# A change to a kernel

A Trainium2 kernel in raw Bass. Each change is traced through the code before it is run; then its result is given, and at the end why.

## The inputs

From the reference program:

~~~python
kernel_name = 'mk_dlrm_tower_d1_rec_r8_f508f8'
~~~

The reference program's inputs, by name, type and shape:

~~~text
r_dense_features: float32 [512, 128]
ids: int32 [512, 26]
tbl_0: float32 [12500, 128]
tbl_1: float32 [1000, 128]
tbl_2: float32 [12500, 128]
tbl_3: float32 [125000, 128]
tbl_4: float32 [12500, 128]
tbl_5: float32 [12500, 128]
tbl_6: float32 [12500, 128]
tbl_7: float32 [1000, 128]
tbl_8: float32 [12500, 128]
tbl_9: float32 [1250, 128]
tbl_10: float32 [1000, 128]
tbl_11: float32 [12500, 128]
tbl_12: float32 [12500, 128]
tbl_13: float32 [1000, 128]
tbl_14: float32 [1000, 128]
tbl_15: float32 [1000, 128]
tbl_16: float32 [1250, 128]
tbl_17: float32 [1000, 128]
tbl_18: float32 [1250, 128]
tbl_19: float32 [12500, 128]
tbl_20: float32 [1000, 128]
tbl_21: float32 [1000, 128]
tbl_22: float32 [1250, 128]
tbl_23: float32 [1000, 128]
tbl_24: float32 [1000, 128]
tbl_25: float32 [1000, 128]
W_top1: float32 [607, 512]
b_top1: float32 [512]
W_top2: float32 [512, 256]
b_top2: float32 [256]
W_top3: float32 [256, 1]
~~~

## The kernel

This version passes the check below.

~~~python
import concourse.bass as bass
from concourse import mybir
from contextlib import ExitStack
P = 128
BATCH = 512
TILES = BATCH // P
DIM = 128
TABLES = 26
FEATURES = TABLES + 1
H1, H2 = 512, 256
ROWS = [12500, 1000, 12500, 125000, 12500, 12500, 12500, 1000, 12500, 1250, 1000, 12500, 12500,
        1000, 1000, 1000, 1250, 1000, 1250, 12500, 1000, 1000, 1250, 1000, 1000, 1000]
ONEHOT = [15, 20, 21, 22, 23, 24, 25]
OH_PARTS = 125
KEPT_RUNS = [(16, 1, 0), (21, 6, 1)]
MAX_CHUNKS = 10
PIECE = MAX_CHUNKS // 2
RAW_SLOTS = 3
PIECE_SLOTS = 2
PAIR_LOADS_PER_PIECE = 4
OH_SLOTS = 4
GROUPS = [[17, 18, 19, 20], [12, 13, 14, 15], [8, 9, 10, 11], [4, 5, 6, 7], [0, 1, 2, 3]]
GPT = len(GROUPS)
GATHER_SLOTS = 3
SPG = 4
QUAD = 32
MOVING = FEATURES + 1
QUARTERS = 4
QG = P // SPG // QUARTERS
QCOLS = P // QUARTERS
GSTRIDE = 128
KT = (FEATURES + 3) // 4
ET_SLOTS = TILES - 1
NK = [min(KT, FEATURES - KT * q) for q in range(4)]
BIAS_ROW = 3 * QUAD + FEATURES
DENSE2 = DIM + FEATURES * TABLES // 2
def chunks(i):
    return ROWS[ONEHOT[i]] // OH_PARTS
def pair_row(g):
    return DIM + g * TABLES - g * (g - 1) // 2
def build(nc, dense, ids, tables, w1, b1, w2, b2, w3, out):
    fp32, f32r, i32 = mybir.dt.float32, mybir.dt.float32r, mybir.dt.int32
    ALU, ACT = mybir.AluOpType, mybir.ActivationFunctionType
    NOH = len(ONEHOT)
    PIECES = 2 * NOH
    NGROUPS = GPT * TILES
    first_chunk = [sum(chunks(j) for j in range(i)) for i in range(NOH + 1)]
    ctx = ExitStack()
    with ctx:
        def sb(name, shape, dt=fp32):
            return ctx.enter_context(nc.sbuf_tensor(name, shape, dt))
        def ps(name, shape, dt=fp32):
            return ctx.enter_context(nc.psum_tensor(name, shape, dt))
        def sem(name):
            return ctx.enter_context(nc.semaphore(name))
        ident = sb("ident", [P, P])
        ids_i = sb("ids_i", [P, TILES, TABLES], i32)
        ids_f = sb("ids_f", [P, TILES, TABLES])
        ids_bc = sb("ids_bc", [P, 2, BATCH], mybir.dt.float16)
        rowid = {c: sb(f"rowid{c}", [P, c]) for c in sorted({chunks(i) for i in range(NOH)})}
        dense_sb = sb("dense_sb", [P, TILES, DIM])
        gathered = sb("gathered", [P, GATHER_SLOTS, 4, DIM])
        et_hi = sb("et_hi", [P, ET_SLOTS, P * QUAD], f32r)
        et_lo = sb("et_lo", [P, ET_SLOTS, P * MOVING], f32r)
        keep_hi = sb("keep_hi", [P, NOH, P], f32r)
        keep_lo = sb("keep_lo", [P, NOH, P], f32r)
        tab_raw = sb("tab_raw", [P, RAW_SLOTS, PIECE * DIM])
        tab_hi = sb("tab_hi", [P, PIECE_SLOTS, PIECE * DIM], f32r)
        tab_lo = sb("tab_lo", [P, PIECE_SLOTS, PIECE * DIM], f32r)
        onehot = sb("onehot", [P, OH_SLOTS, BATCH], f32r)
        dense_hi = sb("dense_hi", [P, 2, P], f32r)
        dense_lo = sb("dense_lo", [P, 2, P], f32r)
        w_raw = sb("w_raw", [P, KT, H1])
        w_mask = sb("w_mask", [P, KT])
        w1_hi = sb("w1_hi", [P, KT + 1, H1], f32r)
        w1_lo = sb("w1_lo", [P, KT + 1, H1], f32r)
        w2_hi = sb("w2_hi", [P, H1 // P, H2], f32r)
        w2_lo = sb("w2_lo", [P, H1 // P, H2], f32r)
        w3_bc = sb("w3_bc", [P, H2])
        g_raw = sb("g_raw", [P, 2, KT, QCOLS])
        g_hi = sb("g_hi", [P, KT, P], f32r)
        g_lo = sb("g_lo", [P, KT, P], f32r)
        h1_sb = sb("h1_sb", [P, H1])
        h1t_hi = sb("h1t_hi", [P, H1 // P, P], f32r)
        h1t_lo = sb("h1t_lo", [P, H1 // P, P], f32r)
        y = sb("y", [P, TILES])
        gram_ps = ps("gram_ps", [P, 4 * 512])
        trans_ps = ps("trans_ps", [P, 2, 512])
        mlp_ps = ps("mlp_ps", [P, H1])
        misc_ps = ps("misc_ps", [P, 512])
        ids_in = sem("ids_in")
        dense_in = sem("dense_in")
        tab_in = [sem(f"tab_in{s}") for s in range(RAW_SLOTS)]
        above_in = sem("above_in")
        below_in = sem("below_in")
        w1_dense_in = sem("w1_dense_in")
        w2_in = sem("w2_in")
        small_in = sem("small_in")
        gather_in = [sem(f"gather_in{s}") for s in range(GATHER_SLOTS)]
        ident_zero = sem("ident_zero")
        pool_consts = sem("pool_consts")
        dve_consts = sem("dve_consts")
        ids_f_ready = sem("ids_f_ready")
        ids_ps_ready = sem("ids_ps_ready")
        ids_bc_ready = sem("ids_bc_ready")
        tab_hi_ready = sem("tab_hi_ready")
        tab_lo_ready = sem("tab_lo_ready")
        onehot_ready = sem("onehot_ready")
        chunk_done = sem("chunk_done")
        oh_done = sem("oh_done")
        oh_copied = sem("oh_copied")
        kept_hi_back = sem("kept_hi_back")
        kept_lo_back = sem("kept_lo_back")
        w_sum_ready = sem("w_sum_ready")
        w_hi_ready = sem("w_hi_ready")
        w_lo_ready = sem("w_lo_ready")
        trans_ready = sem("trans_ready")
        trans_hi_done = sem("trans_hi_done")
        trans_lo_done = sem("trans_lo_done")
        gram_ready = sem("gram_ready")
        moved_act = sem("moved_act")
        moved_dve = sem("moved_dve")
        g_hi_ready = sem("g_hi_ready")
        g_lo_ready = sem("g_lo_ready")
        h1_ready = sem("h1_ready")
        h1_relu = sem("h1_relu")
        h1t_ready = sem("h1t_ready")
        h1t_hi_ready = sem("h1t_hi_ready")
        h1t_lo_ready = sem("h1t_lo_ready")
        h2_ready = sem("h2_ready")
        y_ready = sem("y_ready")
        y_out = sem("y_out")
        def f32(ap):
            return ap.bitcast(fp32)
        def et_cols(et, t, f0, n):
            return et[:, t % ET_SLOTS, :].rearrange("p (n f) -> p f n", n=P)[:, f0:f0 + n, :]
        def et_feature(et, f):
            return et[:, :, :].rearrange("p t (n f) -> p t n f", n=P)[:, :, :, f]
        def et_stationary(t, j):
            return et_hi[:, t % ET_SLOTS, j * P:(j + 1) * P]
        def gram_block(s, q, nk, u):
            v = gram_ps[QUAD * s:QUAD * s + FEATURES, (u % 2) * QG * GSTRIDE:(u % 2 + 1) * QG * GSTRIDE]
            v = v.rearrange("p (j c) -> p c j", c=GSTRIDE)
            c0 = s * MOVING + KT * q
            return v[:, c0:c0 + nk, :]
        def g_block(s, q, nk, u):
            v = g_raw[QUAD * q:QUAD * q + FEATURES, u % 2, 0:nk, :].rearrange("p k (j s) -> p k s j", s=SPG)
            return v[:, :, s, :]
        def quarter(g, u):
            return g[:, :, u * QCOLS:(u + 1) * QCOLS]
        w1_dense_a = h1_sb[:, :]
        w1_dense_b = tab_raw[:, RAW_SLOTS - 1, 0:H1]
        b2_row = tab_raw[0:1, 0, 0:H2]
        ones_row = tab_raw[0:1, 1, 0:P]
        above_loads, below_loads = [], []
        for f in range(FEATURES - 1):
            q, k = divmod(f + 1, KT)
            r = pair_row(f) - k
            above_loads.append((w_raw[QUAD * q + f::QUAD, :, :],
                                w1[r:r + (4 - q) * KT, :].rearrange("(a k) n -> a k n", k=KT)))
        for g in range(FEATURES - 1):
            q, k = divmod(g, KT)
            below_loads.append((w_raw[QUAD * q + g + 1:QUAD * q + FEATURES, k, :],
                                w1[pair_row(g):pair_row(g) + FEATURES - 1 - g, :]))
        below_loads.append((w_raw[BIAS_ROW:BIAS_ROW + 1, KT - 1, :], b1.rearrange("(a n) -> a n", a=1)))
        STAGES = ["dense"] + list(range(KT)) + ["w2"]
        w2_raw = w_raw[:, 0:2, :].rearrange("p a n -> p (a n)").rearrange("p (c n) -> p c n", n=H2)
        block = ctx.enter_context(nc.Block())
        @block.sync
        def _(sp):
            sp.dma_start(ids_i[:, :, :], ids.rearrange("(p t) s -> p t s", t=TILES)).then_inc(ids_in, 16)
            def load_piece(n):
                i, h = n // 2, n % 2
                c = chunks(i) // 2
                if n >= RAW_SLOTS:
                    sp.wait_ge(tab_lo_ready, n - RAW_SLOTS + 1)
                src = tables[ONEHOT[i]].rearrange("(p c) d -> p (c d)", p=OH_PARTS)
                src = src[:, h * c * DIM:(h + 1) * c * DIM]
                sp.dma_start(tab_raw[0:OH_PARTS, n % RAW_SLOTS, 0:c * DIM], src).then_inc(tab_in[n % RAW_SLOTS], 16)
            load_piece(0)
            sp.dma_start(w1_dense_a, w1[0:DIM, :]).then_inc(w1_dense_in, 16)
            sp.dma_start(w1_dense_b, w1[DENSE2:DENSE2 + DIM, :]).then_inc(w1_dense_in, 16)
            load_piece(1)
            sp.dma_start(dense_sb[:, :, :], dense.rearrange("(p t) d -> p t d", t=TILES)).then_inc(dense_in, 16)
            sp.dma_start(w3_bc[:, :], w3.rearrange("a b -> (a b)").partition_broadcast(P)).then_inc(small_in, 16)
            sp.wait_ge(w_sum_ready, 1)
            load_piece(2)
            sp.wait_ge(dve_consts, 1)
            def load_pairs(a, b):
                for n in range(a, min(b, len(above_loads) + len(below_loads))):
                    if n < len(above_loads):
                        sp.dma_start(*above_loads[n]).then_inc(above_in, 16)
                    else:
                        if n == len(above_loads):
                            sp.wait_ge(above_in, 16 * n)
                        sp.dma_start(*below_loads[n - len(above_loads)]).then_inc(below_in, 16)
            for n in range(RAW_SLOTS, PIECES):
                a = (n - RAW_SLOTS) * PAIR_LOADS_PER_PIECE
                load_pairs(a, a + PAIR_LOADS_PER_PIECE)
                load_piece(n)
            load_pairs(a + PAIR_LOADS_PER_PIECE, len(above_loads) + len(below_loads))
            sp.wait_ge(tab_lo_ready, PIECES)
            sp.dma_start(b2_row, b2.rearrange("(a n) -> a n", a=1)).then_inc(small_in, 16)
            sp.wait_ge(w_lo_ready, STAGES.index(1) + 1)
            sp.dma_start(w2_raw, w2.rearrange("(c p) n -> p c n", p=P)).then_inc(w2_in, 16)
            sp.wait_ge(y_ready, TILES)
            sp.dma_start(out.rearrange("(p t) a -> p (t a)", t=TILES), y[:, :]).then_inc(y_out, 16)
            sp.wait_ge(y_out, 16)
        @block.gpsimd
        def _(pool):
            pool.memset(ident[:, :], 0.0).then_inc(ident_zero, 1)
            pool.memset(g_raw[:, :, KT - 1, :], 0.0).then_inc(ident_zero, 1)
            for c, r in rowid.items():
                pool.iota(r[:, :], pattern=[[1, c]], base=0, channel_multiplier=c,
                          allow_small_or_imprecise_dtypes=True).then_inc(pool_consts, 1)
            pool.memset(w_mask[:, :], 2.0).then_inc(ident_zero, 1)
            pool.wait_ge(ident_zero, 3)
            pool.affine_select(out=ident[:, :], in_=ident[:, :], compare_op=ALU.not_equal, fill=1.0, base=0,
                               pattern=[[-1, P]], channel_multiplier=1).then_inc(pool_consts, 1)
            pool.affine_select(out=g_raw[:, :, KT - 1, :], in_=g_raw[:, :, KT - 1, :], compare_op=ALU.not_equal,
                               fill=0.5, base=-BIAS_ROW, pattern=[[0, 2], [0, QCOLS]], channel_multiplier=1)\
                .then_inc(pool_consts, 1)
            for q in range(4):
                m = w_mask[:, 0:NK[q]]
                if q > 0:
                    pool.wait_ge(pool_consts, len(rowid) + 2 + q)
                pool.affine_select(out=m, in_=m, compare_op=ALU.not_equal, fill=0.0, base=-(QUAD + KT) * q,
                                   pattern=[[-1, NK[q]]], channel_multiplier=1).then_inc(pool_consts, 1)
            pool.wait_ge(ids_in, 16)
            for n in range(NGROUPS):
                t, fs = n // GPT, GROUPS[n % GPT]
                if n >= GATHER_SLOTS:
                    pool.wait_ge(trans_ready, n - GATHER_SLOTS + 1)
                for f in fs:
                    if f > 0:
                        pool.indirect_dma_start(
                            out=gathered[:, n % GATHER_SLOTS, f - fs[0], :], out_offset=None, in_=tables[f - 1],
                            in_offset=bass.IndirectOffsetOnAxis(ap=ids_i[:, t, f - 1:f], axis=0),
                        ).then_inc(gather_in[n % GATHER_SLOTS], 16)
        CONSTS = len(rowid) + 2 + 4
        gather_need, gather_count = [], [0] * GATHER_SLOTS
        for n in range(NGROUPS):
            gather_count[n % GATHER_SLOTS] += 16 * sum(f > 0 for f in GROUPS[n % GPT])
            gather_need.append(gather_count[n % GATHER_SLOTS])
        order = [("weights", "dense")]
        n, clock = 0, 9.0
        for piece in range(2 * NOH):
            if piece % 2 == 0 and piece // 2 + 1 < NOH:
                order.append(("ids", piece // 2 + 1))
            order.append(("piece", piece))
            clock += 2.2
            if clock > 4 + 4.2 * (n + 1):
                order.append(("group", n))
                n, clock = n + 1, clock + 0.6
            if piece >= 2 * NOH - 2:
                a = 4 * (piece - 2 * NOH + 2)
                order += [("weights", k) for k in range(a, min(a + 4, KT))]
        def groups(upto):
            nonlocal n
            order.extend(("group", m) for m in range(n, upto))
            n = max(n, upto)
        def grams(t, *us):
            order.extend(("gram", t, u) for u in us)
        groups(8)
        grams(0, 0, 1)
        groups(9)
        grams(0, 2, 3)
        order += [("weights", "w2"), ("kept",)]
        groups(10)
        order += [("mlp1", 0)]
        grams(1, 0)
        order += [("h1t", 0)]
        grams(1, 1, 2, 3)
        groups(12)
        order += [("mlp2", 0), ("mlp1", 1), ("group", 12), ("h1t", 1), ("group", 13), ("mlp2", 1), ("group", 14)]
        n = 15
        grams(2, 0, 1, 2, 3)
        groups(16)
        order += [("mlp1", 2)]
        groups(17)
        order += [("h1t", 2)]
        groups(18)
        order += [("mlp2", 2)]
        groups(20)
        grams(3, 0, 1, 2, 3)
        order += [("mlp1", 3), ("h1t", 3), ("mlp2", 3)]
        @block.tensor
        def _(pe):
            def broadcast_ids(i):
                if i == 0:
                    pe.wait_ge(ids_f_ready, 1)
                    pe.wait_ge(pool_consts, CONSTS)
                else:
                    pe.wait_ge(ids_bc_ready, i)
                for t in range(TILES):
                    s = ONEHOT[i]
                    last = nc.tensor.transpose(misc_ps[:, t * P:(t + 1) * P],
                                               ids_f[:, t, s:s + 1].broadcast_to([P, P]), ident[:, :])
                last.then_inc(ids_ps_ready, 1)
            def piece(n):
                i, h = n // 2, n % 2
                C = chunks(i)
                bank = (i % 2) * 1024
                if h == 0 and i >= 2:
                    pe.wait_ge(oh_copied, i - 1)
                pe.wait_ge(tab_lo_ready, n + 1)
                for c in range(h * C // 2, (h + 1) * C // 2):
                    x = first_chunk[i] + c
                    pe.wait_ge(onehot_ready, x + 1)
                    cc = c - h * C // 2
                    for part, src in enumerate((tab_hi, tab_lo)):
                        last = nc.tensor.matmul(gram_ps[:, bank + part * 512:bank + (part + 1) * 512],
                                                src[0:OH_PARTS, n % PIECE_SLOTS, cc * DIM:(cc + 1) * DIM],
                                                onehot[0:OH_PARTS, x % OH_SLOTS, :],
                                                start=(c == 0), stop=(c == C - 1))
                    last.then_inc(chunk_done, 1)
            def group(n):
                t, fs = n // GPT, GROUPS[n % GPT]
                if n == 0:
                    pe.wait_ge(dense_in, 16)
                if n >= 2:
                    pe.wait_ge(trans_lo_done, n - 1)
                pe.wait_ge(gather_in[n % GATHER_SLOTS], gather_need[n])
                for a, f in enumerate(fs):
                    src = gathered[:, n % GATHER_SLOTS, a, :] if f > 0 else dense_sb[:, t, :]
                    last = nc.tensor.transpose(trans_ps[:, n % 2, a * P:(a + 1) * P], src, ident[:, :])
                last.then_inc(trans_ready, 1)
            def gram(t, u):
                if (t, u) == (0, 0):
                    pe.wait_ge(oh_copied, NOH)
                    pe.wait_ge(dve_consts, 2)
                elif QUARTERS * t + u >= 2:
                    pe.wait_ge(moved_act, QUARTERS * t + u - 1)
                    pe.wait_ge(moved_dve, QUARTERS * t + u - 1)
                if u == 0:
                    pe.wait_ge(trans_lo_done, GPT * (t + 1))
                if t == TILES - 1 and u == 0:
                    pe.wait_ge(kept_hi_back, 1)
                    pe.wait_ge(kept_lo_back, 1)
                for jj in range(QG):
                    j = u * QG + jj
                    a = (u % 2) * QG * GSTRIDE + jj * GSTRIDE
                    dst = gram_ps[:, a:a + SPG * MOVING]
                    his = et_stationary(t, j).rearrange("p (s f) -> p s f", f=QUAD)[:, :, 0:MOVING]
                    los = et_lo[:, t % ET_SLOTS, j * SPG * MOVING:(j + 1) * SPG * MOVING]
                    nc.tensor.matmul(dst.rearrange("p (s f) -> p s f", f=MOVING), et_stationary(t, j), his,
                                     start=True, stop=False)
                    last = nc.tensor.matmul(dst, et_stationary(t, j), los, start=False, stop=True)
                last.then_inc(gram_ready, 1)
            def mlp1(t):
                if t == 0:
                    pe.wait_ge(w_lo_ready, KT + 1)
                else:
                    pe.wait_ge(y_ready, t)
                parts = [(dense_hi[:, t % 2, :], dense_lo[:, t % 2, :], KT)]
                parts += [(g_hi[:, k, :], g_lo[:, k, :], k) for k in range(KT)]
                for n, (hi, lo, k) in enumerate(parts):
                    if n == 1:
                        pe.wait_ge(g_lo_ready, QUARTERS * (t + 1))
                    nc.tensor.matmul(mlp_ps[:, :], hi, w1_hi[:, k, :], start=(n == 0), stop=False)
                    nc.tensor.matmul(mlp_ps[:, :], hi, w1_lo[:, k, :], start=False, stop=False)
                    last = nc.tensor.matmul(mlp_ps[:, :], lo, w1_hi[:, k, :], start=False, stop=(n == KT))
                last.then_inc(h1_ready, 1)
            def h1t(t):
                if t == 0:
                    pe.wait_ge(ids_bc_ready, NOH)
                else:
                    pe.wait_ge(h1t_lo_ready, t)
                pe.wait_ge(h1_relu, t + 1)
                for c in range(H1 // P):
                    last = nc.tensor.transpose(misc_ps[:, c * P:(c + 1) * P], h1_sb[:, c * P:(c + 1) * P], ident[:, :])
                last.then_inc(h1t_ready, 1)
            def mlp2(t):
                if t == 0:
                    pe.wait_ge(small_in, 32)
                    pe.wait_ge(dve_consts, 4)
                    pe.wait_ge(w_lo_ready, len(STAGES))
                h2_ps = mlp_ps[:, 0:H2]
                nc.tensor.matmul(h2_ps, ones_row, b2_row, start=True, stop=False)
                pe.wait_ge(h1t_lo_ready, t + 1)
                for c in range(H1 // P):
                    nc.tensor.matmul(h2_ps, h1t_hi[:, c, :], w2_hi[:, c, :], start=False, stop=False)
                    nc.tensor.matmul(h2_ps, h1t_hi[:, c, :], w2_lo[:, c, :], start=False, stop=False)
                    last = nc.tensor.matmul(h2_ps, h1t_lo[:, c, :], w2_hi[:, c, :], start=False,
                                            stop=(c == H1 // P - 1))
                last.then_inc(h2_ready, 1)
            steps = {"ids": broadcast_ids, "piece": piece, "group": group, "gram": gram, "mlp1": mlp1,
                     "h1t": h1t, "mlp2": mlp2}
            broadcast_ids(0)
            for kind, *at in order:
                if kind in steps:
                    steps[kind](*at)
        @block.scalar
        def _(act):
            def broadcast_ids(i):
                act.wait_ge(ids_ps_ready, i + 1)
                if i >= 2:
                    act.wait_ge(onehot_ready, first_chunk[i - 1])
                nc.scalar.activation(ids_bc[:, i % 2, :], misc_ps[:, :], ACT.Copy).then_inc(ids_bc_ready, 1)
            def split_piece(n):
                c = chunks(n // 2) // 2
                act.wait_ge(tab_in[n % RAW_SLOTS], 16 * (n // RAW_SLOTS + 1))
                if n >= PIECE_SLOTS:
                    m = n - PIECE_SLOTS
                    act.wait_ge(chunk_done, first_chunk[m // 2] + (m % 2 + 1) * chunks(m // 2) // 2)
                nc.scalar.activation(tab_hi[0:OH_PARTS, n % PIECE_SLOTS, 0:c * DIM],
                                     tab_raw[0:OH_PARTS, n % RAW_SLOTS, 0:c * DIM], ACT.Copy)\
                  .then_inc(tab_hi_ready, 1)
            def copy_onehot(i):
                f = ONEHOT[i] + 1
                act.wait_ge(chunk_done, first_chunk[i + 1])
                for n, (et, keep, scale) in enumerate(((et_hi, keep_hi, 0.5), (et_lo, keep_lo, 1.0))):
                    bank = gram_ps[:, (i % 2) * 1024 + n * 512:(i % 2) * 1024 + (n + 1) * 512]
                    nc.scalar.activation(et_feature(et, f),
                                         bank[:, 0:ET_SLOTS * P].rearrange("p (t n) -> p t n", n=P), ACT.Copy,
                                         scale=scale)
                    last = nc.scalar.activation(keep[:, i, :], bank[:, ET_SLOTS * P:], ACT.Copy, scale=scale)
                last.then_inc(oh_copied, 1)
            def piece(n):
                if n + 1 < PIECES:
                    split_piece(n + 1)
                if n % 2 == 1:
                    copy_onehot(n // 2)
            def group(n):
                t, fs = n // GPT, GROUPS[n % GPT]
                act.wait_ge(trans_ready, n + 1)
                if fs[0] == 0:
                    if t >= 2:
                        act.wait_ge(h1_ready, t - 1)
                    nc.scalar.activation(dense_hi[:, t % 2, :], trans_ps[:, n % 2, 0:P], ACT.Copy)
                nc.scalar.activation(et_cols(et_hi, t, fs[0], len(fs)),
                                     trans_ps[:, n % 2, 0:len(fs) * P].rearrange("p (f n) -> p f n", n=P), ACT.Copy,
                                     scale=0.5).then_inc(trans_hi_done, 1)
            def weights(w):
                if w == "dense":
                    act.wait_ge(w_sum_ready, 1)
                    src, dst, scale = w1_dense_a, w1_hi[:, KT, :], 1.0
                elif w == "w2":
                    act.wait_ge(w2_in, 16)
                    src, dst, scale = w2_raw, w2_hi[:, :, :], 1.0
                else:
                    act.wait_ge(pool_consts, CONSTS)
                    act.wait_ge(below_in, 16 * len(below_loads))
                    src, dst, scale = w_raw[:, w, :], w1_hi[:, w, :], w_mask[:, w:w + 1]
                nc.scalar.activation(dst, src, ACT.Copy, scale=scale).then_inc(w_hi_ready, 1)
            def gram(t, u):
                x = QUARTERS * t + u
                act.wait_ge(gram_ready, x + 1)
                if x == 0:
                    act.wait_ge(dve_consts, 3)
                elif x >= 2:
                    act.wait_ge(g_lo_ready, x - 1)
                for s in (0, 1):
                    for q in range(4):
                        last = nc.scalar.activation(g_block(s, q, NK[q], u), gram_block(s, q, NK[q], u), ACT.Copy)
                last.then_inc(moved_act, 1)
                if x == 0:
                    act.wait_ge(pool_consts, CONSTS)
                if u == 0 and t > 0:
                    act.wait_ge(h1_ready, t)
                act.wait_ge(moved_act, x + 1)
                act.wait_ge(moved_dve, x + 1)
                nc.scalar.activation(quarter(g_hi, u), g_raw[:, u % 2, :, :], ACT.Copy).then_inc(g_hi_ready, 1)
            def mlp1(t):
                if t == 0:
                    act.wait_ge(w_lo_ready, 1)
                else:
                    act.wait_ge(h1t_ready, t)
                act.wait_ge(h1_ready, t + 1)
                nc.scalar.activation(h1_sb[:, :], mlp_ps[:, :], ACT.Relu).then_inc(h1_relu, 1)
            def h1t(t):
                act.wait_ge(h1t_ready, t + 1)
                if t > 0:
                    act.wait_ge(h2_ready, t)
                nc.scalar.activation(h1t_hi[:, :, :], misc_ps[:, :].rearrange("p (c n) -> p c n", n=P), ACT.Copy)\
                  .then_inc(h1t_hi_ready, 1)
            def kept():
                act.wait_ge(gram_ready, 2)
                for f0, n, i0 in KEPT_RUNS:
                    last = nc.scalar.activation(et_cols(et_hi, TILES - 1, f0, n), f32(keep_hi[:, i0:i0 + n, :]),
                                                ACT.Copy)
                last.then_inc(kept_hi_back, 1)
            steps = {"ids": broadcast_ids, "piece": piece, "group": group, "weights": weights, "gram": gram,
                     "mlp1": mlp1, "h1t": h1t, "kept": kept}
            broadcast_ids(0)
            split_piece(0)
            for kind, *at in order:
                if kind in steps:
                    steps[kind](*at)
        @block.vector
        def _(dve):
            def split_piece(n):
                c = chunks(n // 2) // 2
                dve.wait_ge(tab_hi_ready, n + 1)
                nc.vector.tensor_tensor(tab_lo[0:OH_PARTS, n % PIECE_SLOTS, 0:c * DIM],
                                        tab_raw[0:OH_PARTS, n % RAW_SLOTS, 0:c * DIM],
                                        f32(tab_hi[0:OH_PARTS, n % PIECE_SLOTS, 0:c * DIM]), ALU.subtract)\
                  .then_inc(tab_lo_ready, 1)
            def onehots(i, h):
                if h == 0:
                    dve.wait_ge(ids_bc_ready, i + 1)
                C = chunks(i)
                for c in range(h * C // 2, (h + 1) * C // 2):
                    x = first_chunk[i] + c
                    if x >= OH_SLOTS:
                        dve.wait_ge(chunk_done, x - OH_SLOTS + 1)
                    nc.vector.tensor_scalar(onehot[0:OH_PARTS, x % OH_SLOTS, :], ids_bc[0:OH_PARTS, i % 2, :],
                                            rowid[C][0:OH_PARTS, c:c + 1], None, ALU.is_equal)\
                      .then_inc(onehot_ready, 1)
            def piece(n):
                if n + 1 < PIECES:
                    split_piece(n + 1)
                    onehots((n + 1) // 2, (n + 1) % 2)
            def group(n):
                t, fs = n // GPT, GROUPS[n % GPT]
                dve.wait_ge(trans_hi_done, n + 1)
                if fs[0] == 0:
                    if t >= 2:
                        dve.wait_ge(h1_ready, t - 1)
                    nc.vector.tensor_tensor(dense_lo[:, t % 2, :], trans_ps[:, n % 2, 0:P],
                                            f32(dense_hi[:, t % 2, :]), ALU.subtract)
                nc.vector.scalar_tensor_tensor(
                    out=et_cols(et_lo, t, fs[0], len(fs)), in0=f32(et_cols(et_hi, t, fs[0], len(fs))), scalar=-2.0,
                    in1=trans_ps[:, n % 2, 0:len(fs) * P].rearrange("p (f n) -> p f n", n=P),
                    op0=ALU.mult, op1=ALU.add).then_inc(trans_lo_done, 1)
            def weights(w):
                if w == "dense":
                    dve.wait_ge(w1_dense_in, 32)
                    nc.vector.tensor_tensor(w1_dense_a, w1_dense_a, w1_dense_b, ALU.add).then_inc(w_sum_ready, 1)
                    src, hi, lo, scale = w1_dense_a, w1_hi[:, KT, :], w1_lo[:, KT, :], 1.0
                elif w == "w2":
                    src, hi, lo, scale = w2_raw, w2_hi[:, :, :], w2_lo[:, :, :], 1.0
                else:
                    src, hi, lo, scale = w_raw[:, w, :], w1_hi[:, w, :], w1_lo[:, w, :], w_mask[:, w:w + 1]
                dve.wait_ge(w_hi_ready, STAGES.index(w) + 1)
                nc.vector.scalar_tensor_tensor(out=lo, in0=src, scalar=scale, in1=f32(hi), op0=ALU.mult,
                                               op1=ALU.subtract).then_inc(w_lo_ready, 1)
            def gram(t, u):
                x = QUARTERS * t + u
                dve.wait_ge(gram_ready, x + 1)
                if x >= 2:
                    dve.wait_ge(g_hi_ready, x - 1)
                for s in (2, 3):
                    for q in range(4):
                        last = nc.vector.tensor_copy(g_block(s, q, NK[q], u), gram_block(s, q, NK[q], u))
                last.then_inc(moved_dve, 1)
                if u == 0 and t > 0:
                    dve.wait_ge(h1_ready, t)
                dve.wait_ge(moved_dve, x + 1)
                dve.wait_ge(g_hi_ready, x + 1)
                nc.vector.tensor_tensor(quarter(g_lo, u), g_raw[:, u % 2, :, :], f32(quarter(g_hi, u)), ALU.subtract)\
                  .then_inc(g_lo_ready, 1)
            def h1t(t):
                dve.wait_ge(h1t_hi_ready, t + 1)
                nc.vector.tensor_tensor(h1t_lo[:, :, :], misc_ps[:, :].rearrange("p (c n) -> p c n", n=P),
                                        f32(h1t_hi[:, :, :]), ALU.subtract).then_inc(h1t_lo_ready, 1)
            def mlp2(t):
                dve.wait_ge(h2_ready, t + 1)
                nc.vector.scalar_tensor_tensor(out=mlp_ps[:, H2:2 * H2], in0=mlp_ps[:, 0:H2], scalar=0.0,
                                               in1=w3_bc[:, :], op0=ALU.max, op1=ALU.mult, accum_out=y[:, t:t + 1])\
                  .then_inc(y_ready, 1)
            nc.vector.memset(w_raw[:, :, :], 0.0).then_inc(dve_consts, 1)
            dve.wait_ge(ids_in, 16)
            nc.vector.tensor_copy(ids_f[:, :, :], ids_i[:, :, :]).then_inc(ids_f_ready, 1)
            for et, f in ((et_hi, QUAD), (et_lo, MOVING)):
                last = nc.vector.memset(f32(et[:, :, :]).rearrange("p t (n f) -> p (t n) f", f=f)[:, :, FEATURES:], 0.0)
            last.then_inc(dve_consts, 1)
            nc.vector.memset(g_raw[:, :, 0:KT - 1, :], 0.0).then_inc(dve_consts, 1)
            def kept():
                dve.wait_ge(gram_ready, 2)
                dve.wait_ge(oh_copied, NOH)
                for f0, n, i0 in KEPT_RUNS:
                    last = nc.vector.tensor_copy(et_cols(et_lo, TILES - 1, f0, n), f32(keep_lo[:, i0:i0 + n, :]))
                last.then_inc(kept_lo_back, 1)
                nc.vector.memset(ones_row, 1.0).then_inc(dve_consts, 1)
            steps = {"piece": piece, "group": group, "weights": weights, "gram": gram, "h1t": h1t, "mlp2": mlp2,
                     "kept": kept}
            dve.wait_ge(pool_consts, CONSTS)
            split_piece(0)
            onehots(0, 0)
            for kind, *at in order:
                if kind in steps:
                    steps[kind](*at)
def kernel(**inputs):
    import numpy as _np
    import concourse.bacc as _bacc
    from concourse import mybir as _mybir
    from concourse.bass_utils import run_bass_kernel_spmd as _run
    nc = _bacc.Bacc("TRN2", target_bir_lowering=False, num_devices=1)
    arrays, aps = {}, {}
    for name, value in inputs.items():
        a = _np.ascontiguousarray(value)
        arrays[f"in_{name}"] = a
        aps[name] = nc.dram_tensor(f"in_{name}", a.shape, _mybir.dt.from_np(a.dtype), kind="ExternalInput").ap()
    out = nc.dram_tensor("out_y", (BATCH, 1), _mybir.dt.float32, kind="ExternalOutput").ap()
    build(nc, aps["r_dense_features"], aps["ids"], [aps[f"tbl_{s}"] for s in range(TABLES)],
          aps["W_top1"], aps["b_top1"], aps["W_top2"], aps["b_top2"], aps["W_top3"], out)
    return _run(nc, [arrays], core_ids=[0]).results[0]["out_y"]
~~~

## The check

Each version is built for the chip and then run in the instruction-level simulator with its race detector on. The run must end, and the outputs must be finite and agree with the reference within bounds. A version can fail by a data race, a semaphore race, a deadlock, NaN or inf, wrong values, a read of memory that it has not written, or a refusal by the build. The simulator fills memory that was never written with NaN and refuses most reads of bytes that still belong to an earlier tile.

## Change 1, to the kernel above

~~~diff
--- before.py
+++ after.py
@@ -243,11 +243,16 @@
             gather_count[n % GATHER_SLOTS] += 16 * sum(f > 0 for f in GROUPS[n % GPT])
             gather_need.append(gather_count[n % GATHER_SLOTS])
         order = [("weights", "dense")]
+        order += [("ids", 0), ("split", 0), ("onehots", 0)]
         n, clock = 0, 9.0
-        for piece in range(2 * NOH):
+        for piece in range(PIECES):
             if piece % 2 == 0 and piece // 2 + 1 < NOH:
                 order.append(("ids", piece // 2 + 1))
             order.append(("piece", piece))
+            if piece + 1 < PIECES:
+                order += [("split", piece + 1), ("onehots", piece + 1)]
+            if piece % 2 == 1:
+                order.append(("copy", piece // 2))
             clock += 2.2
             if clock > 4 + 4.2 * (n + 1):
                 order.append(("group", n))
@@ -260,7 +265,12 @@
             order.extend(("group", m) for m in range(n, upto))
             n = max(n, upto)
         def grams(t, *us):
-            order.extend(("gram", t, u) for u in us)
+            for u in us:
+                order.append(("gram", t, u))
+                if u > 0:
+                    order.append(("gram_split", t, u - 1))
+            if us[-1] == QUARTERS - 1:
+                order.append(("gram_split", t, u))
         groups(8)
         grams(0, 0, 1)
         groups(9)
@@ -351,7 +361,7 @@
                 if t == 0:
                     pe.wait_ge(w_lo_ready, KT + 1)
                 else:
-                    pe.wait_ge(y_ready, t)
+                    pe.wait_ge(h1_relu, t)
                 parts = [(dense_hi[:, t % 2, :], dense_lo[:, t % 2, :], KT)]
                 parts += [(g_hi[:, k, :], g_lo[:, k, :], k) for k in range(KT)]
                 for n, (hi, lo, k) in enumerate(parts):
@@ -365,7 +375,7 @@
                 if t == 0:
                     pe.wait_ge(ids_bc_ready, NOH)
                 else:
-                    pe.wait_ge(h1t_lo_ready, t)
+                    pe.wait_ge(y_ready, t)
                 pe.wait_ge(h1_relu, t + 1)
                 for c in range(H1 // P):
                     last = nc.tensor.transpose(misc_ps[:, c * P:(c + 1) * P], h1_sb[:, c * P:(c + 1) * P], ident[:, :])
@@ -375,9 +385,9 @@
                     pe.wait_ge(small_in, 32)
                     pe.wait_ge(dve_consts, 4)
                     pe.wait_ge(w_lo_ready, len(STAGES))
-                h2_ps = mlp_ps[:, 0:H2]
+                h2_ps = misc_ps[:, 0:H2]
+                pe.wait_ge(h1t_lo_ready, t + 1)
                 nc.tensor.matmul(h2_ps, ones_row, b2_row, start=True, stop=False)
-                pe.wait_ge(h1t_lo_ready, t + 1)
                 for c in range(H1 // P):
                     nc.tensor.matmul(h2_ps, h1t_hi[:, c, :], w2_hi[:, c, :], start=False, stop=False)
                     nc.tensor.matmul(h2_ps, h1t_hi[:, c, :], w2_lo[:, c, :], start=False, stop=False)
@@ -386,7 +396,6 @@
                 last.then_inc(h2_ready, 1)
             steps = {"ids": broadcast_ids, "piece": piece, "group": group, "gram": gram, "mlp1": mlp1,
                      "h1t": h1t, "mlp2": mlp2}
-            broadcast_ids(0)
             for kind, *at in order:
                 if kind in steps:
                     steps[kind](*at)
@@ -416,14 +425,11 @@
                                          scale=scale)
                     last = nc.scalar.activation(keep[:, i, :], bank[:, ET_SLOTS * P:], ACT.Copy, scale=scale)
                 last.then_inc(oh_copied, 1)
-            def piece(n):
-                if n + 1 < PIECES:
-                    split_piece(n + 1)
-                if n % 2 == 1:
-                    copy_onehot(n // 2)
             def group(n):
                 t, fs = n // GPT, GROUPS[n % GPT]
                 act.wait_ge(trans_ready, n + 1)
+                if t == TILES - 1 and n % GPT == 0:
+                    act.wait_ge(gram_ready, QUARTERS)
                 if fs[0] == 0:
                     if t >= 2:
                         act.wait_ge(h1_ready, t - 1)
@@ -454,6 +460,8 @@
                     for q in range(4):
                         last = nc.scalar.activation(g_block(s, q, NK[q], u), gram_block(s, q, NK[q], u), ACT.Copy)
                 last.then_inc(moved_act, 1)
+            def gram_split(t, u):
+                x = QUARTERS * t + u
                 if x == 0:
                     act.wait_ge(pool_consts, CONSTS)
                 if u == 0 and t > 0:
@@ -475,15 +483,14 @@
                 nc.scalar.activation(h1t_hi[:, :, :], misc_ps[:, :].rearrange("p (c n) -> p c n", n=P), ACT.Copy)\
                   .then_inc(h1t_hi_ready, 1)
             def kept():
-                act.wait_ge(gram_ready, 2)
+                act.wait_ge(gram_ready, QUARTERS)
                 for f0, n, i0 in KEPT_RUNS:
                     last = nc.scalar.activation(et_cols(et_hi, TILES - 1, f0, n), f32(keep_hi[:, i0:i0 + n, :]),
                                                 ACT.Copy)
                 last.then_inc(kept_hi_back, 1)
-            steps = {"ids": broadcast_ids, "piece": piece, "group": group, "weights": weights, "gram": gram,
-                     "mlp1": mlp1, "h1t": h1t, "kept": kept}
-            broadcast_ids(0)
-            split_piece(0)
+            steps = {"ids": broadcast_ids, "split": split_piece, "copy": copy_onehot, "group": group,
+                     "weights": weights, "gram": gram, "gram_split": gram_split, "mlp1": mlp1, "h1t": h1t,
+                     "kept": kept}
             for kind, *at in order:
                 if kind in steps:
                     steps[kind](*at)
@@ -496,7 +503,8 @@
                                         tab_raw[0:OH_PARTS, n % RAW_SLOTS, 0:c * DIM],
                                         f32(tab_hi[0:OH_PARTS, n % PIECE_SLOTS, 0:c * DIM]), ALU.subtract)\
                   .then_inc(tab_lo_ready, 1)
-            def onehots(i, h):
+            def onehots(n):
+                i, h = n // 2, n % 2
                 if h == 0:
                     dve.wait_ge(ids_bc_ready, i + 1)
                 C = chunks(i)
@@ -507,13 +515,11 @@
                     nc.vector.tensor_scalar(onehot[0:OH_PARTS, x % OH_SLOTS, :], ids_bc[0:OH_PARTS, i % 2, :],
                                             rowid[C][0:OH_PARTS, c:c + 1], None, ALU.is_equal)\
                       .then_inc(onehot_ready, 1)
-            def piece(n):
-                if n + 1 < PIECES:
-                    split_piece(n + 1)
-                    onehots((n + 1) // 2, (n + 1) % 2)
             def group(n):
                 t, fs = n // GPT, GROUPS[n % GPT]
                 dve.wait_ge(trans_hi_done, n + 1)
+                if t == TILES - 1 and n % GPT == 0:
+                    dve.wait_ge(gram_ready, QUARTERS)
                 if fs[0] == 0:
                     if t >= 2:
                         dve.wait_ge(h1_ready, t - 1)
@@ -544,6 +550,8 @@
                     for q in range(4):
                         last = nc.vector.tensor_copy(g_block(s, q, NK[q], u), gram_block(s, q, NK[q], u))
                 last.then_inc(moved_dve, 1)
+            def gram_split(t, u):
+                x = QUARTERS * t + u
                 if u == 0 and t > 0:
                     dve.wait_ge(h1_ready, t)
                 dve.wait_ge(moved_dve, x + 1)
@@ -556,7 +564,7 @@
                                         f32(h1t_hi[:, :, :]), ALU.subtract).then_inc(h1t_lo_ready, 1)
             def mlp2(t):
                 dve.wait_ge(h2_ready, t + 1)
-                nc.vector.scalar_tensor_tensor(out=mlp_ps[:, H2:2 * H2], in0=mlp_ps[:, 0:H2], scalar=0.0,
+                nc.vector.scalar_tensor_tensor(out=misc_ps[:, H2:2 * H2], in0=misc_ps[:, 0:H2], scalar=0.0,
                                                in1=w3_bc[:, :], op0=ALU.max, op1=ALU.mult, accum_out=y[:, t:t + 1])\
                   .then_inc(y_ready, 1)
             nc.vector.memset(w_raw[:, :, :], 0.0).then_inc(dve_consts, 1)
@@ -567,17 +575,15 @@
             last.then_inc(dve_consts, 1)
             nc.vector.memset(g_raw[:, :, 0:KT - 1, :], 0.0).then_inc(dve_consts, 1)
             def kept():
-                dve.wait_ge(gram_ready, 2)
+                dve.wait_ge(gram_ready, QUARTERS)
                 dve.wait_ge(oh_copied, NOH)
                 for f0, n, i0 in KEPT_RUNS:
                     last = nc.vector.tensor_copy(et_cols(et_lo, TILES - 1, f0, n), f32(keep_lo[:, i0:i0 + n, :]))
                 last.then_inc(kept_lo_back, 1)
                 nc.vector.memset(ones_row, 1.0).then_inc(dve_consts, 1)
-            steps = {"piece": piece, "group": group, "weights": weights, "gram": gram, "h1t": h1t, "mlp2": mlp2,
-                     "kept": kept}
+            steps = {"split": split_piece, "onehots": onehots, "group": group, "weights": weights, "gram": gram,
+                     "gram_split": gram_split, "h1t": h1t, "mlp2": mlp2, "kept": kept}
             dve.wait_ge(pool_consts, CONSTS)
-            split_piece(0)
-            onehots(0, 0)
             for kind, *at in order:
                 if kind in steps:
                     steps[kind](*at)
~~~

### Trace

1. Hunks in order.
   - Order list: ("ids",0), ("split",0), ("onehots",0) enter after ("weights","dense"). The old ACT/DVE `piece` becomes "split", "onehots" and "copy".
   - `grams`: emits "gram_split" one gram late. Touches g_raw, g_hi, g_lo.
   - PE `mlp1`: y_ready becomes h1_relu (mlp_ps). PE `h1t`: h1t_lo_ready becomes y_ready (misc_ps).
   - PE/DVE `mlp2`: h2 moves from mlp_ps to misc_ps, and the h1t_lo_ready wait moves above the bias matmul.
   - ACT/DVE `group`: gram_ready 4 is added at n=15. `kept`: gram_ready 2 becomes 4.
   - ACT/DVE `gram` is cut after the moved increments.

2. Startup. PE ignores "weights", so its first step is still ids 0. ACT formerly did ids 0, split 0, weights dense; now weights dense is first and waits w_sum_ready 1. DVE does `dve.wait_ge(pool_consts, CONSTS)`, then weights dense, which waits w1_dense_in 32. Could that block? SP issues both w1_dense loads after load_piece(0) with no wait before them, and w_sum_ready follows. DVE then waits w_hi_ready 1, which ACT supplies from w_sum_ready. ids_f_ready is raised in the DVE preamble, and the Pool constants depend on no DVE work. SP's `wait_ge(w_sum_ready, 1)` before load_piece(2) still protects w1_dense_b in slot 2. No cycle.

3. Piece loop. Trip 0: ids 1, piece 0 (PE), split 1, onehots 1. Trip 1: piece 1, split 2, onehots 2, copy 0. Trip 13: piece 13, no split, copy 6. ACT formerly did split n+1 and then the copy on odd n, which is identical; DVE also keeps split then onehots. `onehots(n)` derives i,h as n//2, n%2, giving the old arguments. PIECES is 14, equal to 2*NOH. Within a trip the weight stages come after any copy, as before.

4. Groups emitted by the clock. The values 11.2, 14.0, 16.8, then 21.8, 26.8, 29.6, 34.6, 39.6 and 42.4 pass their thresholds, so n is 9 after piece 13. groups(8) and groups(9) add nothing. Group 15 comes only after grams(2,...), so its new wait for gram_ready 4 is met by tile 0's grams, earlier in the order on PE.

5. Gram order, x = 4t+u: g0, g1, s0; g2, s1, g3, s2, s3; g4 (alone), h1t 0, g5, s4, g6, s5, g7, s6, s7; tiles 2 and 3 go g8, g9, s8, g10, s9, g11, s10, s11, and so on. Every split appears once. In `grams`, u after the loop is us[-1]=3.
   ACT g2 waits g_lo_ready 1, from s0, already earlier. g4 needs 3 (s2), g5 needs 4 (s3), g6 needs 5 (s4), g15 needs 14 (s13), all earlier. PE g_x waits moved x-1, from g_(x-2), earlier. No deadlock here.

6. g_raw has two slots. Does g_(x+1) overwrite what s_x reads? Their parities differ. g_x reuses the slot of s_(x-2). ACT's write is held by g_lo_ready x-1, so DVE's split read is complete, and that split itself waited g_hi_ready, so ACT's read is complete too. DVE's write is held by g_hi_ready x-1, covering ACT's read.
   For u >= 2 DVE's own read in s_(x-2) is covered only by queue order. Formerly its own moved_dve wait for g_(x-1) lay between; now, for u >= 2, s_(x-2) and g_x are adjacent. This is write-after-read on one engine. The Trainium skill calls VectorE strict FIFO, says the next op does not start until the pipe empties, and warns only that a same-engine read-after-write is unsafe. The later copy cannot write ahead of the earlier op's reads, so the values survive.

7. Read-after-write in a split. DVE s_x still waits moved_dve x+1 and g_hi_ready x+1; ACT s_x waits moved_act x+1 and moved_dve x+1. Each sem is raised by one engine in order, and a value already at x+2 still implies g_x. The pool_consts wait moved into s0, after ACT g0 writes the Pool-filled plane KT-1. ACT weights 0..6 ran earlier and each waits pool_consts CONSTS, so the memset is ordered before g0.

8. g_hi/g_lo reuse. s4 waits h1_ready 1, and mlp1 0 is before it on PE; s8 waits 2 after mlp1 1; s12 waits 3 after mlp1 2. PE mlp1(t) needs g_lo_ready 4(t+1), with all four splits earlier in the order.

9. mlp_ps. mlp1(t) writes it after h1_relu t, so ACT's Relu read of tile t-1 is finished. Any other user? Both `mlp2` bodies now name misc_ps, so none. dense_hi/dense_lo are covered by gram(t,0)'s trans_lo_done 5(t+1), earlier on PE. h1_sb rewriting still waits h1t_ready t on ACT.

10. misc_ps, tile 0. h1t waits ids_bc_ready 7 and transposes 512 columns. ACT reads, then DVE reads after h1t_hi_ready. PE waits h1t_lo_ready 1, then the bias matmul with start=True clears the bank and writes columns 0..255. The twelve following matmuls accumulate, and no other group opens in that bank. DVE waits h2_ready, reads 0..255 and writes 256..511: one PSUM and one SBUF input, fp32, legal. h1t(1) waits y_ready 1, after that write. Had the bias matmul stayed above the wait it would race, but the wait moved up.
    h1t's dropped h1t_lo_ready t is implied: y_ready t follows h2_ready t, which follows h1t_lo_ready t. The h1t_hi rewrite still waits h2_ready t on ACT.

11. Cross-engine order of the tail: mlp2 0, mlp1 1, group 12, h1t 1, group 13, mlp2 1, group 14. h1t 1 needs y_ready 1 from DVE mlp2 0, earlier. Group 14 needs h1_ready 1; group 19 needs 2. mlp2 0 needs dve_consts 4 from `kept`, earlier. No wait points forward.

12. `kept` writes slot 0 (3%3) after gram_ready 4, when all tile 0 reads are done; gram(3,0) waits kept_hi_back and kept_lo_back. Groups 15-19 do not touch features 16 and 21-26. The ones_row memset still follows every DVE split and precedes mlp2.

13. Weighing. No forward wait, no lost producer and no illegal operand was found. The riskiest new accesses are h2 in misc_ps, closed by `pe.wait_ge(h1t_lo_ready, t + 1)` ahead of the bias and `pe.wait_ge(y_ready, t)` in h1t, and the adjacent DVE write-after-read on g_raw, closed by the in-order queue. The forecast is a pass.

Verdict before the run: it passes the check (chance of passing: 87 in 100).

### Result

The version failed with a data race.

~~~text
RaceCondition: Single-core race (core 0)
WRITE(g_raw) without proper synchronization with prior op READ(g_raw) which is DVE instruction #113, but this WRITE is only synchronized with DVE instructions through #104.
Prior Instruction I-1859 : DVE TensorTensor wait:S[g_hi_ready]>=1 out=[dt.float32r@g_lo_set:[[896, 128], [128, 7], [1, 32]]] in=[dt.float32@g_raw_set:[[448, 128], [1, 224]], dt.float32@g_hi_set:[[896, 128], [128, 7], [1, 32]]] op=AluOpType.subtract  update:S[g_lo_ready]++1
Current Instruction I-1862 : DVE TensorCopy wait:S[g_hi_ready]>=1 out=[dt.float32@g_raw_set+2:[[448, 27], [4, 56]]] in=[dt.float32@gram_ps_set+131128:[[2048, 27], [1, 7], [128, 8]]] 
~~~

## Trying a fix

Step 6 names the pair and wrongly trusts queue order. Prior I-1859 (#113) is DVE's s0 read of `g_raw`; current I-1862 is g2's write. `g_hi_ready` 1 reaches only #104, the last g0 copy. DVE must wait on `g_lo_ready`, which the read itself raises, before its copies.

~~~diff
--- before.py
+++ after.py
@@ -547,4 +547,5 @@
                 if x >= 2:
                     dve.wait_ge(g_hi_ready, x - 1)
+                    dve.wait_ge(g_lo_ready, x - 1)
                 for s in (2, 3):
                     for q in range(4):
~~~

Split x-2 is the subtract that raises `g_lo_ready` to x-1, and it stands before gram x in every tile, so the new wait closes the write-after-read without a forward wait. ACT already waits for the same count. No space or count changes. The remaining risk is a second race in the moved `misc_ps` work or the new startup order; both chains appear closed by `h1t_lo_ready`, `y_ready` and `w_sum_ready`. Chance of passing: 90 in 100.

The patched version passed the check.

The run confirms that the new wait closes the reported race and that no second one was hidden; the patched version was not run on a chip. The patch cures the fault that the check reports: split x-2 itself raises the awaited count. The `g_hi_ready` wait beside it is now redundant. "DVE must wait on `g_lo_ready`" is too strong: `moved_act` >= x + 1 would carry the same order through ACT's `g_lo_ready` wait. The delayed splits stay.

## Why change 1 failed

The check did not take this reuse on DVE as ordered: no wait leads back to the earlier read, or to a later instruction of its queue; its result shows this. Before the change, split x-2 ran ahead of gram x-1's copies, and the next split's `dve.wait_ge(moved_dve, x + 1)` covered it. The delay put the split behind the copies that raise that count.

On a chip, the Trainium skill's model of held Vector instructions applies. Gram 1 last read PSUM from quadrant 3 and gram 2's first copy reads from quadrant 2, so it starts only after every earlier Vector instruction has finished. By that model only the checker objects; not run.

The trace in hindsight. Step 6 saw both the adjacency and the lost `moved_dve` cover, then closed them with "The later copy cannot write ahead of the earlier op's reads". Two things went unchecked. The check runs a race detector, and the original code makes DVE wait on `moved_dve`, a semaphore of its own queue, before the split reads `g_raw`; the trace asked whether values survive, not what wait records the order. It also took the pipe flush as holding every next op, while the Trainium skill adds that a next op that is not held starts earlier. The held test was never applied.

Step 13 repeated the error by naming the "in-order queue" as the closing fact. `dve.wait_ge(g_hi_ready, x - 1)`, beside ACT's `act.wait_ge(g_lo_ready, x - 1)`, showed that only ACT waited for DVE's split. The recount of the group clock in step 4, nine groups, holds.

To carry over. When a software-pipelining change moves a read behind another stage on the same engine, check that an explicit drain, or a wait which leads back to that read, directly or through another engine, or to a later instruction of its queue, still stands between that read and the write that reuses the slot. Queue order alone did not satisfy this race detector.
